# A change to a kernel

A Trainium2 kernel in raw Bass. Each change is traced through the code before it is run; then its result is given, and at the end why.

## The inputs

From the reference program:

~~~python
kernel_name = 'mk_cond_seq_d4_seqx_r4_2608f1'
~~~

The reference program's inputs, by name, type and shape:

~~~text
x: float32 [32, 64, 256]
cond_1024: float32 [32, 256]
mask_BxS_bf0: bool [32, 64]
L0_cond_w_adaln1: float32 [512, 256]
L0_cond_b_adaln1: float32 [512]
L0_cond_w_adaln2: float32 [512, 256]
L0_cond_b_adaln2: float32 [512]
L0_cond_wq: float32 [256, 256]
L0_cond_bq: float32 [256]
L0_cond_wk: float32 [256, 256]
L0_cond_bk: float32 [256]
L0_cond_wv: float32 [256, 256]
L0_cond_bv: float32 [256]
L0_cond_wo: float32 [256, 256]
L0_cond_bo: float32 [256]
L0_cond_w1: float32 [1024, 256]
L0_cond_b1: float32 [1024]
L0_cond_w2: float32 [256, 1024]
L0_cond_b2: float32 [256]
L1_cond_norm1_w: float32 [256]
L1_cond_norm1_b: float32 [256]
L1_cond_norm2_w: float32 [256]
L1_cond_norm2_b: float32 [256]
L1_cond_adaln1_W: float32 [256, 768]
L1_cond_adaln1_b: float32 [768]
L1_cond_adaln2_W: float32 [256, 768]
L1_cond_adaln2_b: float32 [768]
L1_cond_in_proj_W: float32 [256, 1024]
L1_cond_conv_w: float32 [512, 1, 4]
L1_cond_conv_b: float32 [512]
L1_cond_x_proj_W: float32 [512, 80]
L1_cond_dt_proj_W: float32 [16, 512]
L1_cond_dt_proj_b: float32 [512]
L1_cond_A_log: float32 [512, 32]
L1_cond_Dp: float32 [512]
L1_cond_out_proj_W: float32 [512, 256]
L1_cond_w1: float32 [256, 384]
L1_cond_w2: float32 [256, 384]
L1_cond_w3: float32 [384, 256]
L2_cond_Wqkv: float32 [256, 768]
L2_cond_Wproj: float32 [256, 256]
L2_cond_bproj: float32 [256]
L2_cond_W1: float32 [256, 1024]
L2_cond_b1: float32 [1024]
L2_cond_W2: float32 [1024, 256]
L2_cond_b2: float32 [256]
L2_cond_g1: float32 [256]
L2_cond_be1: float32 [256]
L2_cond_g2: float32 [256]
L2_cond_be2: float32 [256]
L2_cond_Wada: float32 [256, 1536]
L2_cond_bada: float32 [1536]
L3_cond_adaln_mamba_w: float32 [256, 768]
L3_cond_adaln_mamba_b: float32 [768]
L3_cond_adaln_mlp_w: float32 [256, 768]
L3_cond_adaln_mlp_b: float32 [768]
L3_cond_mlp_w1: float32 [256, 512]
L3_cond_mlp_w2: float32 [256, 512]
L3_cond_mlp_w3: float32 [512, 256]
L3_cond_fwd_in_w: float32 [256, 1024]
L3_cond_fwd_xproj_w: float32 [512, 640]
L3_cond_fwd_dt_bias: float32 [512]
L3_cond_fwd_A_log: float32 [512, 64]
L3_cond_fwd_D: float32 [512]
L3_cond_fwd_out_w: float32 [512, 256]
L3_cond_bwd_in_w: float32 [256, 1024]
L3_cond_bwd_xproj_w: float32 [512, 640]
L3_cond_bwd_dt_bias: float32 [512]
L3_cond_bwd_A_log: float32 [512, 64]
L3_cond_bwd_D: float32 [512]
L3_cond_bwd_out_w: float32 [512, 256]
~~~

## The kernel

This version passes the check below. Parts that the changes do not touch are left out, as marked.

~~~python
import itertools
from contextlib import ExitStack
import numpy as np
import concourse.bass as bass
from concourse import mybir
P = 128
D = 256
KC = D // P
BATCH, SEQ = 32, 64
TOKENS = BATCH * SEQ
T = 512
NBLK = TOKENS // T
BB = T // SEQ
# ... lines 14 to 18 left out
DI = 512
DC = DI // P
SCALED = 3
# ... lines 22 to 38 left out
VCONV = _at
NVEC = _at + 16
# ... lines 41 to 54 left out
SCALE, SHIFT, GATE = range(3)
# ... lines 56 to 61 left out
RUNS = 2 * NBLK
HIDDEN1 = 3
LOOKAHEAD = 3
RING = 4
DECAYS = {1: 6, 3: 7}
# ... lines 67 to 72 stand in the diff
    return 2 <= r < RUNS and r % 2 == 0
def pipe_jobs3(r):
    run, head = 0 <= r < RUNS, r < RUNS - 1
    jobs = []
    if r >= 3 and r % 2:
        jobs += [("down1", DC, 3)]
# ... lines 79 to 104 left out
def pipe_jobs1(r):
    head, tail = r < RUNS - 1, r >= 2 and r % 2 == 0
    first, gated = r % 2 == 1 and head, r >= 3 and r % 2 == 1 or r == RUNS
    norms = tail or r % 2 == 1 and r > 0
    jobs = []
# ... lines 110 to 115 left out
    if r == RUNS:
        jobs += [("var", KC, 10)]
    if gated:
        jobs += [(f"gate{j}", KC, 3) for j in range(HIDDEN1)]
    if r < RUNS and norms:
        jobs += [("var", KC, 3 if tail or gated and not first else 16)]
# ... lines 122 to 128 stand in the diff
    if gated:
        jobs += [("down0", HIDDEN1, 3), ("down1", HIDDEN1, 8)]
    elif head and r % 2:
        jobs[-1] = ("dt3", 1, 12)
    if 0 <= r and r % 2 == 0 and head:
        jobs += [(f"z{j}", KC, 3) for j in range(DC)]
# ... lines 135 to 137 left out
class Plan:
# ... lines 139 to 147 left out
    def read(self, name, later):
        return self.piece(name, self.at[name][1] - 1) + later
class Pipe:
    def __init__(self, states, together, jobs, stride, starts):
        self.states, self.together, self.jobs = states, together, jobs
# ... lines 153 to 160 left out
PIPES = {1: Pipe(32, 2, pipe_jobs1, 1, lambda r: 2 if r % 2 else 12 if r >= 2 else 28),
         3: Pipe(64, 1, pipe_jobs3, 2, lambda r: 2 if r >= 3 and r % 2 else 13 if r >= 1 else 3)}
SKIPS = (17, 19, 21, 23)
def pipe_steps1():
    pe, act, dve, pool = [], [], [], []
    for r in range(-1, RUNS + 1):
        head, tail = r < RUNS - 1, r >= 2 and r % 2 == 0
        first, gated = r % 2 == 1 and head, r >= 3 and r % 2 == 1 or r == RUNS
# ... lines 169 to 186 left out
        ups = [f"up{j}" for j in range(HIDDEN1)] if gated else []
        if gated:
            a += [f"gate{j}" for j in range(HIDDEN1)] + ([] if first else ["silu_g"])
        if not first:
            v += ups
# ... lines 192 to 201 stand in the diff
            g += ["product0", "product1"]
        if gated:
            v += ["down0", "end0", "down1", "end1"]
        if 0 <= r and r % 2 == 0 and head:
# ... lines 206 to 216 left out
        run, head = 0 <= r < RUNS, r < RUNS - 1
# ... lines 218 to 336 left out
def build(nc, a, out, c_rows):
# ... lines 338 to 341 left out
    with ctx:
# ... lines 343 to 347 left out
        MOD = sb("modulation", [P, len(SITES), 3, KC, BATCH])
        VEC = sb("vectors", [P, NVEC])
# ... lines 350 to 362 left out
        WC = sb("weights_c", [P, 15360])
        WORK = sb("work", [P, 21504])
        PS = ctx.enter_context(nc.psum_tensor("psum", [P, 8, T], f32))
        def region(base, at, *dims):
            n = int(np.prod(dims))
            v = base[:, at:at + n]
            if len(dims) == 1:
                return v
            names = "abcd"[:len(dims)]
            return v.rearrange(f"p ({' '.join(names)}) -> p {' '.join(names)}",
                               **{k: s for k, s in zip(names[1:], dims[1:])})
# ... lines 374 to 379 left out
        S = region(WORK, 14336, PAIRS, HEADS, SEQ)
# ... lines 381 to 392 left out
        Z1, XS1, XC1 = (region(WORK, o, DC, T) for o in (1024, 3072, 5120))
        SOFT1 = region(WORK, 19456, DC, T)
        YT1 = lambda r: region(WORK, 19456, TT, DI) if r < RUNS else region(WC, 6720, TT, DI)
        SG1 = lambda r: region(WORK, 19456, HIDDEN1, T) if r < RUNS else region(WC, 6720, HIDDEN1, T)
        GLU1 = lambda r: region(WORK, 9216, HIDDEN1, T) if r < RUNS else region(WC, 13824, HIDDEN1, T)
        XDBL = region(WC, 6208, T)
        A1 = region(WC, 15168, DC, 32)
# ... lines 400 to 406 stand in the diff
                    ring=[region(WORK, 11264 + 2048 * i, 2, T, 2) for i in range(RING)],
                    c=region(WA, 0, 2, 2, T), xs=XS1, soft=lambda r: SOFT1)}
        H3 = region(WA, 2048, KC, T)
        Z3, XS3 = region(WORK, 1024, DC, T), region(WORK, 3072, DC, T)
        SPENT = MOD[:, :, :, :, :].rearrange("p s k c b -> p (s k c b)")
        DA3 = [region(WORK, 14336 + o, T) for o in (0, 512, 1024, 1536)] + [region(WC, 5632, T), region(WC, 6144, T)]
# ... lines 413 to 418 left out
        BCROW = region(WC, 14848, T)
        HALF = [slice(0, T // 2), slice(T // 2, T)]
        XC_L, SQ_L, RSTD_L = region(WORK, 5120, KC, T), region(WORK, 6144, KC, T), region(WORK, 7168, T)
        SG_L, GLU_L = region(WORK, 9216, DC, T), region(WORK, 11264, DC, T)
# ... lines 423 to 429 stand in the diff
            diagonal=region(WORK, 20992, 2, 2, P),
            decay=DA3,
            b=[region(WORK, 20480 + 256 * i, TT, 64) for i in range(2)],
            ring=[region(WORK, 16384, 2, T, 2), region(WORK, 18432, 2, T, 2),
                  region(WC, 9728, 2, T, 2), region(WC, 11776, 2, T, 2)],
# ... lines 435 to 447 left out
        W1 = dict(inp=region(WC, 0, KC, 2 * DI), bc=region(WC, 2048, DC, 80), dt=region(WC, 2368, DI),
# ... lines 449 to 498 left out
        def _(sp):
# ... lines 500 to 531 left out
            sp.dma_start(squares.rearrange("t (a n) c -> t a (n c)", n=TT),
                         NIL.unsqueeze(1).broadcast_to([P, most // TT, T])).then_inc(dma_nil, 16)
# ... lines 534 to 541 left out
            def c_row(l, r, rows):
                sp.wait_ge(pipe[l]["act"].semaphore, pipe[l]["act"].lead(f"bc@{r - 1}"))
                sp.dma_start(c_rows[r % 2, 0:PIPES[l].states, :], rows).then_inc(crow_out[l], 16)
# ... lines 545 to 582 left out
            sp.wait_ge(scan_sems[1]["prod_ready"], RUNS * PIPES[1].states)
# ... lines 584 to 646 left out
        def _(pe):
            def pipeline(l):
                pl, st, ss, buf = PIPES[l], pipe[l], scan_sems[l], AHEAD[l]
                mine = st["pe"]
                pe.wait_ge(dma_w[l], 16 * NW[l])
                def made(engine, name):
                    pe.wait_ge(st[engine].semaphore, st[engine].lead(name))
# ... lines 654 to 667 left out
                    def product(name, readers, weights, moving, ready=None, rows=P):
                        bank = next(banks)
                        for k in range(len(moving)):
                            yield plan.piece(name, k)
                            if k == 0:
                                claim(bank, *readers)
                            if ready:
                                ready(k)
                            last = nc.tensor.matmul(PS[0:rows, bank, :], weights[k], moving[k],
                                                    start=(k == 0), stop=(k == len(moving) - 1))
                        last.then_inc(mine.sem(f"{name}@{r}"), 1)
# ... lines 679 to 688 left out
                def chunk(w, j):
                    return [w[:, k, j * P:(j + 1) * P] for k in range(w.shape[1])]
                def tail(r, product, turn, by, yt, w, loaded=None):
# ... lines 692 to 694 left out
                    def gated(k):
# ... lines 696 to 715 left out
                def beside1(r):
                    product, turn, by = jobs_of(r)
                    head, ends = r < RUNS - 1, r >= 2 and r % 2 == 0
                    norm1, gated = r % 2 == 1 and head, r >= 3 and r % 2 == 1 or r == RUNS
# ... lines 720 to 745 left out
                    def up():
                        for j in range(HIDDEN1):
                            yield from product(f"up{j}", [by("dve", f"up{j}")], chunk(WM1["w2"], j), h2)
                    if gated and not norm1:
# ... lines 750 to 756 stand in the diff
                            yield from up()
                    if head:
                        for j in range(DC):
                            yield from product(f"dt{j}", [by("dve", f"dt{j}")], [W1["dt"][0:32, j * P:(j + 1) * P]],
                                               [XDBL[0:32, :]], first(lambda: made("act", f"bc@{r}")))
# ... lines 762 to 881 left out
                def scan_input(q):
# ... lines 883 to 885 left out
                    if j == 0:
                        if n == 0:
                            made("dve", f"dtx3@{r - 1}")
                        pe.wait_ge(ss["scaled_ready"], s + 1)
                        if n >= 2 * MADE_HERE and n % 2 == 0:
                            pe.wait_ge(diagonal_loaded[l][n // 2 % 2],
                                       16 * (r * (pl.states // 4 - MADE_HERE // 2) + n // 4 - MADE_HERE // 2 + 1))
# ... lines 893 to 900 stand in the diff
                    for t in range(scaled):
                        last = nc.tensor.transpose(PS[:, bank, t * P:(t + 1) * P],
                                                   buf["scaled"][s % INPUTS][t][:, j * P:(j + 1) * P], IDENT[:, :])
                    last.then_inc(ss["input_ready"], 1)
                def add_up(s, i):
# ... lines 906 to 910 left out
                    if i == 0:
                        pe.wait_ge(ss["prod_ready"], s + 1)
# ... lines 913 to 918 left out
                    if i == TT - 1:
                        last.then_inc(ss["sum_done"], 1)
                def add_skip(r, i):
# ... lines 922 to 928 left out
                    if i == TT - 1:
                        last.then_inc(ss["skip_added"], 1)
# ... lines 931 to 954 left out
            def attention(l, following, preceding=None):
                st = steps[l]
                mine = st["pe"]
                def made(engine, name):
                    pe.wait_ge(st[engine].semaphore, st[engine].lead(name))
                reader = {}
                def claim(bank, *readers):
                    for semaphore, count in reader.get(bank, ()):
# ... lines 963 to 981 left out
                for i in range(-1 if l == 0 else 0, NBLK + 1):
                    now, mlp, nxt = 0 <= i < NBLK, i >= 1, i < NBLK
                    def by(engine, name):
                        return st[engine].semaphore, st[engine].lead(f"{name}@{i}")
                    def ahead(second, last):
                        name = second if l == 0 else last
                        while i == NBLK and name and pipe[l + 1]["pe"].next < pipe[l + 1]["pe"].place[f"{name}@-1"]:
                            next(following)
# ... lines 990 to 992 left out
                    def product(name, bank, reads, weights, moving, ready=None):
                        claim(bank, reads)
                        for k in range(len(moving)):
                            if ready:
                                ready(k)
                            last = nc.tensor.matmul(PS[:, bank, :], weights[k], moving[k],
                                                    start=(k == 0), stop=(k == len(moving) - 1))
                        last.then_inc(mine.sem(f"{name}@{i}"), 1)
# ... lines 1001 to 1184 left out
        def _(act):
# ... lines 1186 to 1193 left out
            def pipeline(l):
                pl, st, ss, buf = PIPES[l], pipe[l], scan_sems[l], AHEAD[l]
                mine = st["act"]
                def made(engine, name):
                    act.wait_ge(st[engine].semaphore, st[engine].lead(name))
# ... lines 1199 to 1202 left out
                def copy_sums(r, yt, done):
                    yield 6
                    made("pe", f"dtx3@{r - 2}")
                    act.wait_ge(ss["sum_done"], r * pl.states)
# ... lines 1207 to 1213 left out
                def deviation(r, plan, rstd, done):
                    yield plan.read("var", 2)
                    made("pe", f"var@{r}")
                    f(rstd, rstd, ACT.Ln, bias=EPSC[:, 0:1]).then_inc(done("var"), 1)
# ... lines 1218 to 1232 left out
                def scaled_inputs(r, plan, bank, done):
                    for t in (0, 1):
                        yield plan.read(f"dtx{t}", 2)
                        made("pe", f"dtx{t}@{r}")
                        f(buf["dtx"][(r + 1) % 2][:, t, :], bank[f"dtx{t}"], ACT.Copy).then_inc(done(f"dtx{t}"), 1)
                def beside1(r):
                    plan, bank, done = jobs_of(r)
                    head, ends = r < RUNS - 1, r >= 2 and r % 2 == 0
                    norm1, gated = r % 2 == 1 and head, r >= 3 and r % 2 == 1 or r == RUNS
                    norms = ends or r % 2 == 1 and r > 0
                    def silu_x(at, source, ready):
                        yield at
                        ready()
                        tables(SILU)
                        if gated and r < RUNS:
                            made("act", f"gate2@{r}")
# ... lines 1249 to 1256 stand in the diff
                        far, near = TAP1[:, j % 2, 0, :], TAP1[:, j % 2, 1, :]
                        f(far, bank[f"in{j}"], ACT.Copy).then_inc(done(f"raw{j}"), 1)
                        made("act", f"raw{j}@{r}")
                        at = VCONV + j * 4
                        f(near, far, ACT.Copy, scale=VEC[:, at + 1:at + 2]).then_inc(done(f"near{j}"), 1)
                        made("act", f"near{j}@{r}")
                        f(far, far, ACT.Copy, scale=VEC[:, at:at + 1]).then_inc(done(f"far{j}"), 1)
                    def low_rank():
                        yield plan.read("bc", 2)
                        made("pe", f"bc@{r}")
                        if r >= 0:
                            act.wait_ge(crow_out[1], 16 * (r + 1))
# ... lines 1269 to 1275 stand in the diff
                        yield from copy_sums(r, YT1(r), done)
                    if head and r % 2 == 0:
                        yield from silu_x(25, XC1, added)
                    if norms:
# ... lines 1280 to 1284 left out
                    if gated:
                        for j in range(HIDDEN1):
                            yield plan.read(f"gate{j}", 2)
                            made("pe", f"gate{j}@{r}")
                            f(SG1(r)[:, j, :], bank[f"gate{j}"], ACT.Copy).then_inc(done(f"gate{j}"), 1)
                        if not norm1:
                            yield from gate(r, SG1(r), plan.read("gate2", 4), "gate2", "silu_g", done)
# ... lines 1292 to 1300 stand in the diff
                    if 0 <= r and r % 2 == 0 and head:
                        yield from gate(r, Z1, plan.read("z3", 5), "z3", "silu_z", done, "dve")
                    if head:
                        yield plan.read("bt", 2)
# ... lines 1305 to 1312 left out
                def beside3(r):
# ... lines 1314 to 1331 left out
                    if closes(r):
                        made("act", f"gate3@{r}")
                        f(SG3, SG3, ACT.Silu).then_inc(done("silu_g"), 1)
                    if head:
                        made("dve", f"in3@{r}")
                        f(XS3, XS3, ACT.Silu).then_inc(done("silu_x"), 1)
# ... lines 1338 to 1341 left out
                    if head:
# ... lines 1343 to 1347 left out
                        f(BCROW, bank["bc"], ACT.Copy).then_inc(done("bc"), 1)
# ... lines 1349 to 1356 left out
                def finish():
                    def done(name):
                        return mine.sem(name)
                    def bank_pair(first):
                        return PS[:, first:first + 2, :].rearrange("p b (j n) -> p (b j) n", n=T // 2)
                    act.wait_ge(ss["sum_done"], RUNS * pl.states)
# ... lines 1363 to 1367 left out
                    for i in range(2):
                        made("pe", f"var_{i}")
                        f(RSTD_L[:, HALF[i]], PS[:, 4 + i, 0:T // 2], ACT.Ln, bias=EPSC[:, 0:1]).then_inc(done(f"var_{i}"), 1)
# ... lines 1371 to 1376 left out
                def decay_of(q):
# ... lines 1378 to 1384 left out
                    if q >= DECAYS[l]:
                        act.wait_ge(ss["state_ready"], q - DECAYS[l] + 1)
# ... lines 1387 to 1389 left out
                    f(seqs[:, :, lo:lo + SEQ - 1], dts[:, :, lo:lo + SEQ - 1], ACT.Exp,
                      scale=rate).then_inc(ss["decay_ready"], 1)
                def scale_input(s, t):
                    r, n = divmod(s, pl.states)
                    if t == 0 and s >= INPUTS:
                        act.wait_ge(ss["input_ready"], (s - INPUTS + 1) * DC)
                    if n == 0:
                        if t == 0:
                            made("act", f"dtx1@{r - 1}")
                        if t == 2:
                            made("dve", f"dtx2@{r - 1}")
# ... lines 1401 to 1407 stand in the diff
                    if t < scaled:
                        last = f(buf["scaled"][s % INPUTS][t], buf["dtx"][r % 2][:, t, :], ACT.Copy, scale=weight)
                        if t == scaled - 1 and loaded:
                            last.then_inc(ss["scaled_ready"], 1)
                    elif not loaded:
                        f(buf["diagonal"][:, s // 2 % 2, s % 2, :], IDENT[:, :], ACT.Copy,
                          scale=weight).then_inc(ss["scaled_ready"], 1)
# ... lines 1415 to 1435 left out
            def attention(l, following, preceding=None):
# ... lines 1437 to 1439 left out
                for i in range(-1 if l == 0 else 0, NBLK + 1):
                    now, mlp, nxt = 0 <= i < NBLK, i >= 1, i < NBLK
                    def made(engine, name):
                        act.wait_ge(st[engine].semaphore, st[engine].lead(f"{name}@{i}"))
                    def done(name):
                        return mine.sem(f"{name}@{i}")
                    def ahead(second, last):
                        name = second if l == 0 else last
                        while i == NBLK and name and pipe[l + 1]["act"].next < pipe[l + 1]["act"].place[f"{name}@-1"]:
                            next(following)
# ... lines 1450 to 1452 left out
                    def project(name, dst, bank):
                        for c in range(KC):
                            made("pe", f"{name}{c}")
                            f(dst[:, c, :], PS[:, bank + c, :], ACT.Identity,
                              bias=vec(cfg["b" + name], c)).then_inc(done(f"{name}{c}"), 1)
# ... lines 1458 to 1460 left out
                    def rsqrt(name, bank, rstd):
                        made("pe", f"{name}_var")
                        f(rstd, PS[:, bank, :], ACT.Ln, bias=EPSC[:, 0:1]).then_inc(done(f"{name}_var"), 1)
# ... lines 1464 to 1485 left out
                    def gelus(*chunks):
                        tables(GELU)
                        for j in chunks:
                            made("pe", f"up{j}")
                            f(G[l][:, j, :], PS[:, (6, 7, 5)[j % 3], :], ACT.Gelu,
                              bias=vec(cfg["b1"], j)).then_inc(done(f"gelu{j}"), 1)
# ... lines 1492 to 1551 left out
        def _(dve):
# ... lines 1553 to 1557 left out
            def pipeline(l):
                pl, st, ss, buf = PIPES[l], pipe[l], scan_sems[l], AHEAD[l]
                mine = st["dve"]
                def made(engine, name):
                    dve.wait_ge(st[engine].semaphore, st[engine].lead(name))
# ... lines 1563 to 1566 left out
                def by_sequence(ap):
                    return ap.rearrange("p (b s) -> p b s", s=SEQ)
                def zero_first(q):
                    col = SEQ - 1 if q // pl.steps % 2 else 0
                    v.memset(by_sequence(buf["decay"][q % DECAYS[l]])[:, :, col:col + 1], 0.0).then_inc(ss["zeroed"], 1)
                def gated(r, plan, bank, done, name, total, c, b, site):
# ... lines 1573 to 1576 left out
                    v.tensor_tensor(product, product, gate, ALU.mult).then_inc(done(name), 1)
# ... lines 1578 to 1580 left out
                def tail(r, plan, bank, done, yt, z, z_made, b, between=()):
                    yield 9
                    made("pe", f"dtx3@{r - 2}")
                    dve.wait_ge(ss["sum_done"], r * pl.states)
# ... lines 1585 to 1588 left out
                    for i in range(TT):
# ... lines 1590 to 1594 left out
                        v.tensor_tensor(paired(YG, i), bank[f"ytb{i}"].rearrange("p (t j) -> p j t", j=2),
                                        paired(z, i), ALU.mult).then_inc(done(f"ytb{i}"), 1)
# ... lines 1597 to 1604 left out
                def normed(r, plan, bank, done):
# ... lines 1606 to 1608 left out
                    v.tensor_tensor(XC, XC, bank["var"].unsqueeze(1).broadcast_to([P, KC, T]),
                                    ALU.mult).then_inc(done("normed"), 1)
# ... lines 1611 to 1616 left out
                def scaled_inputs(r, plan, bank, done):
                    for t in (2, 3):
                        yield plan.read(f"dtx{t}", 3)
                        made("pe", f"dtx{t}@{r}")
# ... lines 1621 to 1648 stand in the diff
                    norm1, mlp = r % 2 == 1 and head, r >= 3 and r % 2 == 1 or r == RUNS
                    norms = ends or r % 2 == 1 and r > 0
                    nb = (r + 1) // 2 % NBLK if r % 2 else r // 2 - 1
                    if ends:
# ... lines 1653 to 1659 left out
                    if mlp:
                        for j in range(HIDDEN1):
# ... lines 1662 to 1664 left out
                            v.tensor_tensor(GLU1(r)[:, j, :], SG1(r)[:, j, :], bank[f"up{j}"],
                                            ALU.mult).then_inc(done(f"up{j}"), 1)
# ... lines 1667 to 1680 left out
                def beside3(r):
# ... lines 1682 to 1715 left out
                    if closes(r):
                        for j in range(DC):
# ... lines 1718 to 1720 left out
                            v.tensor_tensor(GLU3[:, j, :], SG3[:, j, :], bank[f"up{j}"],
                                            ALU.mult).then_inc(done(f"up{j}"), 1)
# ... lines 1723 to 1729 left out
                def finish():
                    b = NBLK - 1
                    def done(name):
                        return mine.sem(name)
# ... lines 1734 to 1737 left out
                    def residual(name, total, i, bank, site):
# ... lines 1739 to 1742 left out
                        v.tensor_tensor(product, product, gate, ALU.mult).then_inc(done(f"{name}_{i}"), 1)
                        made("dve", f"{name}_{i}")
                        x = X[:, :, b * T + i * T // 2:b * T + (i + 1) * T // 2]
                        v.tensor_tensor(x, x, halved(PS[:, bank, :]), ALU.add).then_inc(done(f"{total}_{i}"), 1)
                    dve.wait_ge(ss["sum_done"], RUNS * pl.states)
# ... lines 1748 to 1764 left out
                    for i in range(2):
                        made("act", f"rstd_{i}")
                        made("pool", f"scaled_{i}")
                        v.tensor_tensor(XC_L[:, :, HALF[i]], XC_L[:, :, HALF[i]],
                                        RSTD_L[:, HALF[i]].unsqueeze(1).broadcast_to([P, KC, T // 2]),
                                        ALU.mult).then_inc(done(f"normed_{i}"), 1)
                    for i in range(2):
                        made("pe", f"up_{i}")
                        made("act", f"silu_g_{i}")
                        v.tensor_tensor(GLU_L[:, :, HALF[i]], SG_L[:, :, HALF[i]], bank_pair(2 + 2 * i),
                                        ALU.mult).then_inc(done(f"up_{i}"), 1)
# ... lines 1776 to 1781 left out
                for q in range(pl.scans):
                    s, j = divmod(q, DC)
                    r, step = divmod(q, pl.steps)
                    dve.wait_ge(ss["input_ready"], q + 1)
                    dve.wait_ge(ss["decay_ready"], q + 1)
                    if j == 0 and s >= RING:
                        dve.wait_ge(ss["sum_done"], s - RING + 1)
                    if step < DECAYS[l]:
                        dve.wait_ge(ss["zeroed"], r * DECAYS[l] + step + 1)
                    along = slice(None, None, -1) if r % 2 else slice(None)
                    v.tensor_tensor_scan(buf["ring"][s % RING][:, j // 2, along, j % 2], buf["decay"][q % DECAYS[l]][:, along],
                                         PS[:, 4 + q % LOOKAHEAD, along], 0.0, ALU.mult,
                                         ALU.add).then_inc(ss["state_ready"], 1)
                    soon = q + DECAYS[l] - 1
                    if q > 0 and soon < pl.scans and soon % pl.steps < DECAYS[l]:
                        dve.wait_ge(ss["state_ready"], q)
# ... lines 1798 to 1809 left out
            def attention(l, following, preceding=None):
# ... lines 1811 to 1846 left out
                for i in range(-1 if l == 0 else 0, NBLK + 1):
                    now, mlp, nxt = 0 <= i < NBLK, i >= 1, i < NBLK
                    upcoming = 2 * l if i + 1 < NBLK else 2 * l + 2
                    def made(engine, name, at=i):
                        dve.wait_ge(st[engine].semaphore, st[engine].lead(f"{name}@{at}"))
                    def done(name):
                        return mine.sem(f"{name}@{i}")
                    def ahead(second, last):
                        name = second if l == 0 else last
                        while i == NBLK and name and pipe[l + 1]["dve"].next < pipe[l + 1]["dve"].place[f"{name}@-1"]:
                            next(following)
# ... lines 1858 to 1860 left out
                    def residual(total, source, at, c, bank, bias, gate):
# ... lines 1862 to 1867 left out
                        by_sequence = MOD[:, gate, GATE, c, (i - 1) * BB:i * BB].unsqueeze(2).broadcast_to([P, BB, SEQ])
                        v.scalar_tensor_tensor(out=seqs(PS[:, bank, :]), in0=seqs(PS[:, bank, :]), scalar=bias,
                                               in1=by_sequence, op0=ALU.add,
                                               op1=ALU.mult).then_inc(done(f"{total}{c}_gated"), 1)
# ... lines 1872 to 1877 left out
                    def add_chunks(name, of, to):
                        v.tensor_tensor(to[:, 0, :], of[:, 0], of[:, 1], ALU.add).then_inc(done(name), 1)
                    def normed(name, h, rstd):
                        made("act", f"{name}_rstd")
                        made("dve", f"{name}_scaled")
                        v.tensor_tensor(h, h, rstd.unsqueeze(1).broadcast_to([P, KC, T]),
                                        ALU.mult).then_inc(done(f"{name}_normed"), 1)
# ... lines 1885 to 1888 left out
                    def seen(p):
# ... lines 1890 to 1892 left out
                        v.scalar_tensor_tensor(
                            out=s, in0=PS[:, 0:2, :].rearrange("p c (h m) -> p (c h) m", m=SEQ),
                            scalar=float(HD) ** -0.5, in1=add.unsqueeze(1).broadcast_to([P, HEADS, SEQ]),
                            op0=ALU.mult, op1=ALU.add).then_inc(done(f"seen{p}"), 1)
# ... lines 1897 to 1910 left out
                            site_made(s, (7, 6, 5)[s % 3])
                    behind("mean")
                    if mlp:
                        for c, bank in enumerate((7, 3)):
# ... lines 1915 to 1921 stand in the diff
                        n = (i + 1) % NBLK
# ... lines 1923 to 1929 stand in the diff
                    if mlp:
                        if l == 0 and i == NBLK:
                            site_made(6, 4)
                        made("act", "ln2_square")
                        add_chunks("ln2_squares", LN_A[1], LN_A[1])
                        v.tensor_tensor(both(H2), both(LN_A[0]), wide(2 * l + 1, SCALE, i - 1),
                                        ALU.mult).then_inc(done("ln2_scaled"), 1)
# ... lines 1937 to 1958 left out
                    if nxt:
                        v.tensor_tensor(both(NEXT_A[0]), both(NEXT_A[0]), wide(upcoming, SCALE, (i + 1) % NBLK),
                                        ALU.mult).then_inc(done("next_scaled"), 1)
# ... lines 1962 to 1999 left out
        def _(pool):
# ... lines 2001 to 2008 left out
            def pipeline(l):
                pl, st, ss, buf = PIPES[l], pipe[l], scan_sems[l], AHEAD[l]
                mine = st["pool"]
                halves = (slice(0, 2), slice(2, 4))
                def made(engine, name):
                    pool.wait_ge(st[engine].semaphore, st[engine].lead(name))
                def sequences(ap):
                    return ap.rearrange("p c (b s) -> p c b s", s=SEQ)
                def by_sequence(ap):
                    return ap.rearrange("p (b s) -> p b s", s=SEQ)
                def wide(site, kind, b):
                    return MOD[:, site, kind, :, b * BB:(b + 1) * BB].unsqueeze(3).broadcast_to([P, KC, BB, SEQ])
                def skip(r, done):
                    at = VCOL["L1_cond_Dp" if l == 1 else f"L3_cond_{DIRS[r % 2]}D"]
                    for i, two in enumerate(halves):
# ... lines 2024 to 2027 left out
                        g.tensor_tensor(to.rearrange("p (t j) -> p j t", j=2), buf["xs"][:, two, :],
                                        VEC[:, at + 2 * i:at + 2 * i + 2].unsqueeze(2).broadcast_to([P, 2, T]),
                                        ALU.mult).then_inc(done(f"skip{i}"), 1)
                def add_halves(name, of, done):
                    g.tensor_tensor(SQ[:, 0, :], of[:, 0, :], of[:, 1, :], ALU.add).then_inc(done(name), 1)
                def norm(r, plan, done, site, to, nb, free, later=None):
# ... lines 2034 to 2042 left out
                    g.tensor_tensor(sequences(XC), sequences(XC), wide(site, SCALE, nb),
                                    ALU.mult).then_inc(done("scaled"), 1)
# ... lines 2045 to 2051 left out
                def multiply(r, i, done):
                    dt, two = buf["dt"][(r + 1) % 2], halves[i]
                    made("act", f"softplus@{r}")
                    g.tensor_tensor(buf["soft"](r)[:, two, :], dt[:, two, :], buf["xs"][:, two, :],
                                    ALU.mult).then_inc(done(f"product{i}"), 1)
                def beside1(r):
# ... lines 2058 to 2060 left out
                    def done(name):
                        return mine.sem(f"{name}@{r}")
                    if 0 <= r < RUNS:
                        yield from skip(r, done)
                    if norm1:
# ... lines 2066 to 2072 stand in the diff
                                made("act", f"{scaled}{j}@{r}")
                                made("dve", f"back{j}_1@{r}")
                                if shift == 3:
                                    made("pool", f"back{j}_2@{r}")
                                to = by_sequence(XC1[:, j, :])[:, :, 0:SEQ - shift]
                                of = by_sequence(TAP1[:, j % 2, 3 - shift, :])[:, :, shift:SEQ]
                                g.tensor_tensor(to, to, of, ALU.add).then_inc(done(f"back{j}_{shift}"), 1)
# ... lines 2080 to 2086 left out
                    def done(name):
                        return mine.sem(f"{name}@{r}")
# ... lines 2089 to 2100 left out
                def finish():
                    def modulate(name, to, of, kind, op, i):
                        b = (NBLK - 1) * BB
                        mod = MOD[:, 7, kind, :, b + i * BB // 2:b + (i + 1) * BB // 2]
                        g.tensor_tensor(sequences(to[:, :, HALF[i]]), sequences(of[:, :, HALF[i]]),
                                        mod.unsqueeze(3).broadcast_to([P, KC, BB // 2, SEQ]),
                                        op).then_inc(mine.sem(f"{name}_{i}"), 1)
# ... lines 2108 to 2113 left out
                def fourth_chunk(s):
                    r, n = divmod(s, pl.states)
                    if n < INPUTS:
                        made("act", f"bt@{r - 1}")
# ... lines 2118 to 2135 stand in the diff
                    g.tensor_tensor(state, state, row.unsqueeze(1).unsqueeze(3).broadcast_to([P, 2, T, 2]),
                                    ALU.mult).then_inc(ss["prod_ready"], 1)
                    r, n = divmod(s, pl.states)
# ... lines 2139 to 2149 left out
            def attention(l, preceding=None):
# ... lines 2151 to 2157 left out
                for i in range(NBLK):
                    def made(engine, name):
                        pool.wait_ge(st[engine].semaphore, st[engine].lead(f"{name}@{i}"))
# ... lines 2161 to 2171 left out
                    def normalise(p):
                        made("dve", f"inverse{p}")
                        g.tensor_tensor(S[:, p, :, :], S[:, p, :, :],
                                        inverse[:, p, :].unsqueeze(2).broadcast_to([P, HEADS, SEQ]),
                                        ALU.mult).then_inc(mine.sem(f"norm{p}@{i}"), 1)
# ... lines 2177 to 2190 left out
                    if l == 0 and i == 0:
                        pool.wait_ge(mods_psum, SITES_AHEAD)
                        g.memset(W1["dt"][0:32, :], 0.0).then_inc(rank_zeroed, 1)
# ... lines 2194 to 2233 left out
~~~

## The check

Each version is built for the chip and then run in the instruction-level simulator with its race detector on. The run must end, and the outputs must be finite and agree with the reference within bounds. A version can fail by a data race, a semaphore race, a deadlock, NaN or inf, wrong values, a read of memory that it has not written, or a refusal by the build. The simulator fills memory that was never written with NaN and refuses most reads of bytes that still belong to an earlier tile.

## Change 1, to the kernel above

~~~diff
--- before.py
+++ after.py
@@ -67,6 +67,8 @@
 INPUTS = 3
 MADE_HERE = 2
 PREPARE = 10
+CONVOLVE = {True: [("conv", 0), ("back", 0), ("back", 1), ("conv", 1), ("conv", 2), ("back", 2), ("conv", 3), ("back", 3)],
+            False: [("conv", 0), ("back", 0), ("back", 1), ("conv", 1), ("conv", 2), ("conv", 3)]}
 def normalises(r):
     return r % 2 == 1 and 0 < r < RUNS - 1 or closes(r)
 def closes(r):
@@ -122,7 +124,7 @@
     if gated and not first:
         jobs += [(f"up{j}", KC, 3) for j in range(HIDDEN1)]
     if first:
-        jobs += [(f"in{j}", KC, 10) for j in range(DC - 1)] + [("in3", KC, 14 if gated else 12), ("bc", DC, 3)]
+        jobs += [(f"in{j}", KC, 7 if r < 0 else 10) for j in range(DC - 1)] + [("in3", KC, 15 if gated else 12), ("bc", DC, 3)]
         jobs += [(f"up{j}", KC, 3) for j in range(HIDDEN1)] if gated else []
     if head:
         jobs += [(f"dt{j}", 1, 4) for j in range(DC)]
@@ -192,10 +194,10 @@
         if r < RUNS and norms:
             a += ["var", "rstd"]
         if first:
-            v += [n for j in range(DC) for n in (f"conv{j}_0", f"back{j}_0", f"back{j}_1", f"conv{j}_1", f"conv{j}_2",
-                                                 f"conv{j}_3")] + ups
-            g += [f"back{j}_{k}" for j in range(DC) for k in (2, 3)]
-            a += [f"{n}{j}" for j in range(DC) for n in ("raw", "near", "far")] + (["silu_g"] if gated else []) + ["silu_x", "bc"]
+            v += [f"{d}{j}_{i}" for j in range(DC) for d, i in CONVOLVE[r < 0]] + ups
+            g += [f"back{j}_{i}" for j in range(DC) for i in (2, 3)] if r >= 0 else []
+            taps = [f"{n}{j}" for j in range(DC) for n in ("raw", "near", "far")] if r >= 0 else []
+            a += taps[:9] + (["silu_g"] if gated else []) + ["silu_x"] + taps[9:] + ["bc"]
         if head:
             a += ["softplus"]
             v += [f"dt{j}" for j in range(DC)]
@@ -400,7 +402,7 @@
         AHEAD = {
             1: dict(dt=(region(WORK, 7168, DC, T), region(WA, 4096, DC, T)),
                     dtx=(region(WORK, 9216, TT, DI), region(WA, 2048, TT, DI)),
-                    by_pool=None, scaled=[[region(WC, 6720 + 1536 * i + 512 * t, DI) for t in range(SCALED)] for i in range(INPUTS)],
+                    by_pool=lambda s: False, scaled=[[region(WC, 6720 + 1536 * i + 512 * t, DI) for t in range(SCALED)] for i in range(INPUTS)],
                     diagonal=region(WC, 14400, 2, 2, P),
                     decay=[region(WC, 11328 + 512 * i, T) for i in range(DECAYS[1])],
                     b=[region(WC, 14912 + 128 * i, TT, 32) for i in range(2)],
@@ -423,7 +425,7 @@
         AHEAD[3] = dict(
             dt=(region(WORK, 5120, DC, T), region(WORK, 7168, DC, T)),
             dtx=(region(WORK, 9216, TT, DI), region(WA, 2048, TT, DI)),
-            by_pool=0,
+            by_pool=lambda s: s % INPUTS == 0 or s % INPUTS == 2 and closes(s // 64) and s % 2 == 0,
             scaled=[[region(WORK, 11264 + o, DI) for o in (0, 512, 1024)] + [region(SPENT, T, DI)],
                     [region(WORK, 11264 + o, DI) for o in (1536, 2048, 2560)],
                     [region(WORK, 0, DI), region(WORK, 512, DI), region(WC, 13824, DI), region(WC, 14336, DI)]],
@@ -750,7 +752,7 @@
                         yield from up()
                     if norm1:
                         for j in range(DC):
-                            yield from product(f"in{j}", [by("act", f"raw{j}")], chunk(W1["inp"], j), h,
+                            yield from product(f"in{j}", [by("act", f"raw{j}") if r >= 0 else by("dve", f"back{j}_3")], chunk(W1["inp"], j), h,
                                                first(lambda: h_made(r)))
                         yield from low_rank()
                         if gated:
@@ -893,8 +895,8 @@
                     if q >= LOOKAHEAD:
                         pe.wait_ge(ss["state_ready"], q - LOOKAHEAD + 1)
                     scaled = len(buf["scaled"][s % INPUTS])
-                    if j == 0 and s % INPUTS == buf["by_pool"]:
-                        pe.wait_ge(ss["fourth_ready"], s // INPUTS + 1)
+                    if j == 0 and buf["by_pool"](s):
+                        pe.wait_ge(ss["fourth_ready"], len([k for k in range(s + 1) if buf["by_pool"](k)]))
                     if scaled == SCALED:
                         nc.tensor.matmul(PS[:, bank, SCALED * P:T], buf["dtx"][r % 2][:, SCALED, j * P:(j + 1) * P],
                                          buf["diagonal"][:, s // 2 % 2, s % 2, :], start=True, stop=True)
@@ -1249,8 +1251,8 @@
                             f(SG1(r), SG1(r), ACT.Silu).then_inc(done("silu_g"), 1)
                         f(XS1, source, ACT.Silu).then_inc(done("silu_x"), 1)
                         tables(EXP_LN)
-                    def taps(j, later):
-                        yield plan.read(f"in{j}", later)
+                    def taps(j):
+                        yield plan.read(f"in{j}", 6)
                         made("dve", f"conv{j}_3@{r}")
                         if j >= 2:
                             made("pool", f"back{j - 2}_3@{r}")
@@ -1269,7 +1271,7 @@
                         f(XDBL[0:80, :], bank["bc"][0:80, :], ACT.Copy).then_inc(done("bc"), 1)
                     def added():
                         act.wait_ge(ss["skip_added"], r + 1)
-                        made("pool", f"back3_3@{r - 1}")
+                        made("pool" if r >= 2 else "dve", f"back3_3@{r - 1}")
                     def convolved():
                         made("dve", f"conv3_3@{r}")
                     if ends:
@@ -1292,9 +1294,12 @@
                     if r < RUNS and norms:
                         yield from deviation(r, plan, bank["var"], done)
                     if norm1:
-                        for j in range(DC):
-                            yield from taps(j, 9)
+                        if r >= 0:
+                            for j in range(DC - 1):
+                                yield from taps(j)
                         yield from silu_x(plan.read("in3", 7), XS1, convolved)
+                        if r >= 0:
+                            yield from taps(DC - 1)
                         yield from low_rank()
                     if head:
                         yield from softplus(r, plan, done)
@@ -1401,7 +1406,7 @@
                     weight = buf["b"][r % 2][:, t, n:n + 1]
                     scaled = len(buf["scaled"][s % INPUTS])
                     loaded = n >= 2 * MADE_HERE or scaled == TT
-                    if s % INPUTS == buf["by_pool"]:
+                    if buf["by_pool"](s):
                         scaled = SCALED
                     if n < INPUTS and t == SCALED and scaled == TT:
                         made("dve", f"dtx3@{r - 1}")
@@ -1621,28 +1626,31 @@
                         v.tensor_copy(buf["dtx"][(r + 1) % 2][:, t, :], bank[f"dtx{t}"]).then_inc(done(f"dtx{t}"), 1)
                 def convolve(r, plan, bank, done, j):
                     x = by_sequence(bank[f"in{j}"])
-                    ahead, back = by_sequence(XS1[:, j, :]), by_sequence(XC1[:, j, :])
-                    tap = lambda shift: VEC[:, VCONV + j * 4 + 3 - shift:VCONV + j * 4 + 4 - shift]
+                    totals = {"conv": by_sequence(XS1[:, j, :]), "back": by_sequence(XC1[:, j, :])}
                     bias = vec("L1_cond_conv_b", j)
                     yield plan.read(f"in{j}", 3)
                     made("pe", f"in{j}@{r}")
                     if r >= 0:
                         dve.wait_ge(ss["skip_added"], r + 1)
-                    v.tensor_scalar(XS1[:, j, :], bank[f"in{j}"], tap(0), bias, ALU.mult,
-                                    ALU.add).then_inc(done(f"conv{j}_0"), 1)
-                    v.tensor_scalar(back[:, :, SEQ - 1:SEQ], x[:, :, SEQ - 1:SEQ], tap(0), bias, ALU.mult,
-                                    ALU.add).then_inc(done(f"back{j}_0"), 1)
-                    yield plan.read(f"in{j}", 4)
-                    made("dve", f"conv{j}_0@{r}")
-                    v.scalar_tensor_tensor(out=back[:, :, 0:SEQ - 1], in0=x[:, :, 1:SEQ], scalar=tap(1),
-                                           in1=ahead[:, :, 0:SEQ - 1], op0=ALU.mult,
-                                           op1=ALU.add).then_inc(done(f"back{j}_1"), 1)
-                    for shift in (1, 2, 3):
-                        yield plan.read(f"in{j}", 4 + shift // 2)
-                        made("dve", f"back{j}_1@{r}" if shift == 1 else f"conv{j}_{shift - 1}@{r}")
-                        inside = ahead[:, :, shift:SEQ]
-                        v.scalar_tensor_tensor(out=inside, in0=x[:, :, 0:SEQ - shift], scalar=tap(shift), in1=inside,
-                                               op0=ALU.mult, op1=ALU.add).then_inc(done(f"conv{j}_{shift}"), 1)
+                    for i, (d, shift) in enumerate(CONVOLVE[r < 0]):
+                        weight = VEC[:, VCONV + j * 4 + 3 - shift:VCONV + j * 4 + 4 - shift]
+                        if i > 1:
+                            yield plan.read(f"in{j}", 3 + i // 2)
+                        if (d, shift) == ("conv", 0):
+                            v.tensor_scalar(XS1[:, j, :], bank[f"in{j}"], weight, bias, ALU.mult,
+                                            ALU.add).then_inc(done(f"conv{j}_0"), 1)
+                            continue
+                        if (d, shift) == ("back", 0):
+                            v.tensor_scalar(totals[d][:, :, SEQ - 1:SEQ], x[:, :, SEQ - 1:SEQ], weight, bias, ALU.mult,
+                                            ALU.add).then_inc(done(f"back{j}_0"), 1)
+                            continue
+                        before = {("back", 1): f"conv{j}_0", ("conv", 1): f"back{j}_1"}
+                        made("dve", before.get((d, shift), f"{d}{j}_{shift - 1}") + f"@{r}")
+                        inside = slice(0, SEQ - shift) if d == "back" else slice(shift, SEQ)
+                        of = x[:, :, shift:SEQ] if d == "back" else x[:, :, 0:SEQ - shift]
+                        plus = totals["conv" if shift == 1 else d][:, :, inside]
+                        v.scalar_tensor_tensor(out=totals[d][:, :, inside], in0=of, scalar=weight, in1=plus,
+                                               op0=ALU.mult, op1=ALU.add).then_inc(done(f"{d}{j}_{shift}"), 1)
                 def beside1(r):
                     plan, bank, done = jobs_of(r)
                     head, ends = r < RUNS - 1, r >= 2 and r % 2 == 0
@@ -1915,7 +1923,7 @@
                             residual("x", "proj", i - 1, c, bank, vec(cfg["bo"], c), site(0))
                         made("dve", "x1")
                         add_chunks("ln2_added", X[:, :, (i - 1) * T:i * T], LN_A[1])
-                        ahead("conv0_3", "in1")
+                        ahead("back0_3", "in1")
                     if nxt:
                         if l == 0 and i + 1 < NBLK:
                             dve.wait_ge(dma_x[i + 1], 16)
@@ -1923,7 +1931,7 @@
                         add_chunks("next_added", X[:, :, n * T:(n + 1) * T], NEXT_A[1])
                     if mlp:
                         centre("ln2", LN_A[0], 5, i - 1)
-                        ahead("conv2_0", "in3")
+                        ahead("conv1_1", "in3")
                     if nxt:
                         centre("next", NEXT_A[0], 4, (i + 1) % NBLK)
                     behind("normed")
@@ -2066,7 +2074,7 @@
                         yield from norm(r, plan, done, 2 if head else 4, H, nb, f"z3@{r - 1}" if r > 0 else None)
                     if ends:
                         yield from norm(r, plan, done, 3, H1B, nb, f"up2@{r - 1}" if r >= 4 else None)
-                    if r % 2 and head:
+                    if r % 2 and head and r >= 0:
                         for j in range(DC):
                             for shift, scaled in ((2, "near"), (3, "far")):
                                 yield plan.read(f"in{j}", 5 + shift)
@@ -2118,18 +2126,19 @@
                         made("dve", f"dtx3@{r - 1}")
                     if s >= INPUTS:
                         pool.wait_ge(ss["input_ready"], (s - INPUTS + 1) * DC)
-                    g.tensor_scalar(buf["scaled"][s % INPUTS][SCALED], buf["dtx"][r % 2][:, SCALED, :],
-                                    buf["b"][r % 2][:, SCALED, n:n + 1], None, ALU.mult).then_inc(ss["fourth_ready"], 1)
+                    g.tensor_tensor(buf["scaled"][s % INPUTS][SCALED], buf["dtx"][r % 2][:, SCALED, :],
+                                    buf["b"][r % 2][:, SCALED, n:n + 1].broadcast_to([P, DI]),
+                                    ALU.mult).then_inc(ss["fourth_ready"], 1)
                 yield from beside(-1)
                 yield
-                if buf["by_pool"] is not None:
+                if buf["by_pool"](0):
                     pool.wait_ge(steps[l - 1]["dve"].semaphore, steps[l - 1]["dve"].lead(f"end1@{NBLK}"))
-                    fourth_chunk(buf["by_pool"])
+                    fourth_chunk(0)
                 for s in range(RUNS * pl.states):
                     if s % 2 == 0:
                         pool.wait_ge(c_loaded[l][s // 2 % 2], 16 * (s // 4 + 1))
                     pool.wait_ge(ss["state_ready"], s * DC + DC)
-                    if s % INPUTS == buf["by_pool"] and s + INPUTS < RUNS * pl.states:
+                    if s + INPUTS < RUNS * pl.states and buf["by_pool"](s + INPUTS):
                         fourth_chunk(s + INPUTS)
                     state = buf["ring"][s % RING]
                     row = buf["c"][:, s // 2 % 2, s % 2, :]
~~~

### Trace

1. Hunks in diff order.
 - CONVOLVE is added: eight DVE operations per chunk for r<0, six otherwise.
 - `pipe_jobs1`: the `in{j}` gap becomes 7 for r<0, and in3's becomes 15 when gated.
 - `pipe_steps1`: DVE names come from CONVOLVE, Pool `back*` and ACT taps exist only for r>=0, and silu_g and silu_x move before chunk 3's taps.
 - `by_pool` becomes a predicate; layer 3 adds some slot-2 inputs.
 - The PE reader of the `in{j}` bank at r<0 becomes DVE `back{j}_3`, and the `fourth_ready` wait uses a counted value.
 - ACT: `taps`, `added` and the order in `beside1` change.
 - DVE: `convolve` is rewritten and the names in two `ahead` calls change.
 - Pool: the back taps are skipped at r=-1, and the fourth chunk becomes a `tensor_tensor`.

2. DVE names against emission. For r=-1 the list per chunk is conv0, back0, back1, conv1, conv2, back2, conv3, back3. `convolve` enumerates the same `CONVOLVE[r < 0]` and increments `done(f"{d}{j}_{shift}")`. For r=1 both sides give six names ending in conv3. The old order (conv0, back0, back1, conv1, conv2, conv3) is unchanged there. The sequences agree.

3. Arithmetic of the taps.
 - back_1: `inside` is 0:63, `of` is x[1:64], and `plus` is XS1[0:63] because shift is 1. That is the old operation.
 - conv_1: `inside` is 1:64, `of` is x[0:63], in place.
 - back_2 at r=-1: XC1[0:62] += x[2:64]*VEC[VCONV+4j+1]. The ACT near scale is `at + 1`, the same column.
 - back_3: XC1[0:61] += x[3:64]*VEC[VCONV+4j], which is far's column.
 - Column 63 comes from back_0 alone. The values match the former Pool path.

4. Does each DVE operation wait for its predecessor, since the Trainium skill says the DRAIN does not make a same-engine read-after-write safe? back_1 waits conv_0. conv_1 waits back_1, which also covers overwriting the XS1 that back_1 read. conv_2 waits conv_1, and back_2 waits back_1. conv_3 waits conv_2, and back_3 waits back_2. back_0 and back_1 write disjoint columns (63 and 0:63). Each instruction has one PSUM tensor and one SBUF tensor, so the limit of one PSUM tensor input holds. Closed by `before.get((d, shift), f"{d}{j}_{shift - 1}")`.

5. The `in{j}` bank at r=-1. Is any reader later than `back{j}_3`? ACT no longer reads it and Pool cannot. back_3 is the last of eight in an in-order queue, so the registered reader is the last one. For timing, DVE yields run at read+3 to read+6, and the next chunk starts 7 or more pieces later at its own read+3. No yield goes backwards between chunks. For r>=0 the reader is raw, and `made("dve", f"conv{j}_3@{r}")` in `taps` puts raw after all DVE reads.

6. Who waits for the finished XC1? silu_x at r=0 calls `added`, which waits on dve `back3_3@-1`, written at r=-1. At r=2, 4 and 6 it waits on pool `back3_3@1`, `@3` and `@5`, all of which Pool still emits because r>=0. At r=-1 silu_x reads XS1 after `conv3_3@-1`. Both names exist and cover the readers.

7. ACT order. For r=1, 3 and 5 the emission is taps 0, 1, 2, then silu_g if gated, silu_x, tap 3, bc. The list is `taps[:9]`, silu_g, silu_x, `taps[9:]`, bc, and nine names is three chunks of three. At r=-1 neither side has taps. The yield goes from in3+7 down to in3+6; the earlier code went from 9 down to 7 at the same place, so a backward yield is no new form.

8. Can tap 3 behind silu_x make a cycle? silu_x waits conv3_3 and, if gated, gate2. Neither depends on raw3; DVE's conv3_3 reads in3's bank and XS1, not what raw3 writes. Tap 3 waits Pool `back1_3@r`, whose inputs are near1 and far1, emitted by ACT before silu_x. Pool's back3_2 then waits near3, emitted in ACT's same region of pieces. silu_x overwrites XS1 while Pool works on XC1 and TAP1, so there is no overlap. PE's reuse of in3's bank waits for raw3, which ACT emits before low_rank's bc copy. No cycle shows.

9. TAP1 reuse across runs: at r=3, tap 0 rewrites half 0, which Pool read for back2_3@1. ACT's silu_x at r=2 waited for pool `back3_3@1`, later in Pool's order, and that wait completed before ACT's r=3 work. At r=1 no prior Pool read of a tap exists now. Closed by `added`.

10. The `ahead` names. With l=0 DVE looks up `back0_3@-1` (index 7 of chunk 0) and `conv1_1@-1` (index 8+3=11); both are in the new list. The former targets were 5 and 12, so the progress is similar, and DVE's needs are PE's in0 and in1. ACT's calls of `ahead` are left out. A removed name such as raw0@-1 would fail there, but no printed line shows one, so this stays open.

11. Layer 3's `by_pool`. s=0 true; s=2 false since closes(0) is false; s=3 true. In run 2 (s 128 to 191), s=128 has 128%3=2 and is even, so it is true, as is 134; 131 is odd, so false. In run 4, 256 and 257 are false, 258 is true by slot 0, and 260 is true. In run 6, 384 and 386 are true. Pool issues 0 first, then s+3 at each s, covering every s>=3 in increasing order; 1 and 2 are false. PE waits for the count of true k<=s, exactly the increment for s. Layer 1 always gives False.

12. ACT at s=128: `loaded` is computed with scaled=4, so it is True. Then `scaled = SCALED` gives three copies, with the increment at t=2. At t=3 `elif not loaded` is false, so `scaled_ready` rises once. At a false slot-2 input such as 131, ACT writes t=3 and increments there. Slot 2 has four pieces, so index SCALED exists (WC 14336).

13. Is the slot's fourth piece ordered as writers alternate? Pool at s=128 waits `input_ready` >= 126*4=504, so PE has read input 125, which it did after ACT's write. ACT at s=131, t=0 waits 129*4=516, so PE has read 128 after `fourth_ready`. Both directions close.

14. First-in-run data. At n=0 (s=128) Pool waits bt@1 and dtx3@1, and so for 384 and 386. In run 4, 258 has n=2 and waits, so 260 follows it. Later overwrites of dtx and b come from PE jobs issued after PE waited for those fourth chunks. Could waiting for dtx3@1 in iteration 125 stall a cycle? Run 3's first input, 192, already imposes the same distance at iteration 189, as does 384. PE's dtx3 and DVE's copy sit in run 1's plan, whose exact end is not printed; nothing printed makes them depend on product 125.

15. The new Pool operand is a [P,1] SBUF column broadcast with step 0 to [P,512], with an SBUF input and output. GpSimd may read that, and the elementwise product equals the scalar product.

16. The in3 gap grows by one only when gated, and r<0 shrinks. Whether the plan still fits its run is decided in left-out lines; the printed lines show no overrun.

17. Weighing: no printed fault is found. The riskiest new access is Pool's write into slot 2's fourth piece, closed by `pool.wait_ge(ss["input_ready"], (s - INPUTS + 1) * DC)` and the counted `fourth_ready` wait. The remaining risk is an unseen ACT `ahead` name or a schedule cycle near run boundaries. The forecast is a pass.

Verdict before the run: it passes the check (chance of passing: 77 in 100).

### Result

The version passed the check. It also gave the right result on a Trainium2 chip.

## Why change 1 passed

A near version failed with a data race:

~~~text
PsumBankConflict: PSUM bank conflict (core 0): PE WRITE(psum) and the earlier DVE READ(psum) both use PSUM bank 3, partitions 0-31, and nothing orders them: the earlier instruction is DVE instruction #227 and engine PE is only synchronized with DVE instructions through #226.
[cut]
~~~

From that version to this one:

~~~diff
--- before.py
+++ after.py
@@ -753,5 +753,5 @@
                     if norm1:
                         for j in range(DC):
-                            yield from product(f"in{j}", [by("act", f"raw{j}") if r >= 0 else by("dve", f"conv{j}_3")], chunk(W1["inp"], j), h,
+                            yield from product(f"in{j}", [by("act", f"raw{j}") if r >= 0 else by("dve", f"back{j}_3")], chunk(W1["inp"], j), h,
                                                first(lambda: h_made(r)))
                         yield from low_rank()
@@ -1924,5 +1924,5 @@
                         made("dve", "x1")
                         add_chunks("ln2_added", X[:, :, (i - 1) * T:i * T], LN_A[1])
-                        ahead("conv0_3", "in1")
+                        ahead("back0_3", "in1")
                     if nxt:
                         if l == 0 and i + 1 < NBLK:
~~~

The easiest place to break is the PSUM bank of an `in{j}` product at r=-1. There DVE now does all the taps, and ACT, whose `raw{j}` copy used to be the registered last reader, no longer reads the bank. `CONVOLVE[True]` ends with `("conv", 3), ("back", 3)`, so two DVE reads of the bank come last and `back{j}_3` is the final one. PE's `by("dve", f"back{j}_3")` registers that reader, and `claim(bank, *readers)` waits for it before a later product writes.

The near version registered `conv{j}_3`, one instruction short. Its message says that PE's write to bank 3 met the read of DVE #227, while PE was synchronized only through #226. These are likely `back{j}_3` and `conv{j}_3` of one chunk; the message names neither, nor the chunk. The other differing line, the name in `ahead("conv0_3", "in1")`, only moves the point up to which DVE's next pipeline is emitted at build time; `ahead` itself adds no wait.

The rule is in the message (an unordered PE write and DVE read of one bank and quadrant) and in the Trainium skill's PSUM page, which calls the overlap a hardware error. For r>=0 the bank stays protected by `raw{j}`, which follows `made("dve", f"conv{j}_3@{r}")`.

The trace in hindsight. The forecast was right. Step 5 decided it: it asked for a reader later than `back{j}_3`, found that ACT no longer reads the bank, and closed the bank on the last of eight operations. The near version fails at that point. Step 17 nevertheless ranked Pool's slot-2 write as riskiest; its closing in step 13 recounts correctly (126*4=504, 129*4=516).

Steps 10, 14 and 16 rested on left-out lines. The pass settles their doubts for the simulator: the build met no missing `ahead` name, no cycle stopped the run at input 128, and the longer in3 gap fitted. The right result on a chip agrees.

To carry over. When a change moves the last reads of a PSUM bank to another engine or reorders them, list every read of that bank in the new order and check that the writer's wait covers the final one, separately for each case of r.
